# A change to a kernel

A Trainium2 kernel in raw Bass. Each change is traced through the code before it is run; then its result is given, and at the end why.

## The inputs

From the reference program:

~~~python
kernel_name = 'mk_xattn_ffn_d1_seqx_r4_d457e2'
~~~

The reference program's inputs, by name, type and shape:

~~~text
x: float32 [4, 512, 512]
ctx_1024: float32 [4, 512, 256]
L0_xattn_Wq: float32 [128, 256]
L0_xattn_bq: float32 [128]
L0_xattn_Wk: float32 [128, 256]
L0_xattn_bk: float32 [128]
L0_ffn_gate_w: float32 [8, 512]
L0_ffn_w_gate: float32 [8, 512, 352]
L0_ffn_w_up: float32 [8, 512, 352]
L0_ffn_w_down: float32 [8, 352, 512]
L0_ffn_sw_gate: float32 [512, 1408]
L0_ffn_sw_up: float32 [512, 1408]
L0_ffn_sw_down: float32 [1408, 512]
L0_ffn_shared_gate_w: float32 [512, 1]
~~~

## The kernel

This version passes the check below. Parts that the changes do not touch are left out, as marked.

~~~python
from contextlib import ExitStack
import concourse.bass as bass
from concourse import mybir
ALU = mybir.AluOpType
ACT = mybir.ActivationFunctionType
AX = mybir.AxisListType
F32 = mybir.dt.float32
F16 = mybir.dt.float16
BF16 = mybir.dt.bfloat16
P = 128
HI, LO = 0, 1
PAIRS = ((HI, HI), (HI, LO), (LO, HI))
TOP_K = 2
EARLY = 5
AT_POINT = {
    (0, "start"): [("load", 0)],
    (0, "up"): [("ctx", 0)],
    (0, "down"): [("stats1", 0)],
    (1, "gate"): [("ctx", 1)],
    (1, "up"): [("qk", 0)],
    (2, "gate"): [("qk", 1)],
    (2, "up"): [("energy", 0)],
    (2, "down"): [("energy", 1), ("norm1", 0)],
    (3, "gate"): [("energy", 2)],
    (3, "up"): [("energy", 3)],
    (3, "down"): [("x", 0), ("scale", 0)],
    (4, "gate"): [("x", 1)],
    (4, "up"): [("x", 2)],
    (4, "down"): [("x", 3)],
    (5, "gate"): [("attn", 0)],
    (5, "up"): [("attn", 1)],
    (5, "down"): [("attn", 2)],
    (6, "gate"): [("attn", 3)],
    (6, "up"): [("mix", 0)],
    (6, "down"): [("mix", 1)],
    (7, "gate"): [("mix", 2)],
    (7, "up"): [("mix", 3)],
    (7, "down"): [("stats2", 0)],
    (8, "start"): [("norm2", 0)],
    (8, "up"): [("h", 0)],
    (8, "down"): [("h", 1)],
    (9, "gate"): [("h", 2)],
    (9, "up"): [("h", 3)],
    (9, "down"): [("logits", 0)],
    (10, "gate"): [("route", 0)],
}
AT_POINT_FIRST = {
    (0, "gate"): [("mix", 0)],
    (0, "up"): [("mix", 1)],
    (1, "gate"): [("mix", 2)],
    (1, "up"): [("mix", 3)],
    (1, "down"): [("stats2", 0)],
    (2, "down"): [("norm2", 0)],
    (3, "gate"): [("h", 0)],
    (3, "up"): [("h", 1)],
    (3, "down"): [("h", 2)],
    (4, "gate"): [("h", 3)],
    (4, "down"): [("logits", 0)],
    (5, "gate"): [("route", 0)],
}
ROUTE_STEPS = 11
GATE, UP, DOWN = 0, 1, 2
def build_xattn_moe(nc, x, ctx_in, w_q, b_q, w_k, b_k, gate_w, w_gate, w_up, w_down,
                    sw_gate, sw_up, sw_down, shared_gate_w, out, combine_dram):
    B, S, H = x.shape
    C = ctx_in.shape[2]
    E, _, I = w_gate.shape
    IS = sw_gate.shape[1]
    D = w_q.shape[0]
    RT = S // P
    KC = H // P
    CC = C // P
    EG = IS // I
    NG = E // EG + 1
    UT = IS // P
    NL = E + 1
    NC = NG * EG
    assert D == P and S == H and EG * I == IS and UT * P == IS and E % EG == 0
    EPS = 1e-5
    ATT_SCALE = 1024.0
    BORROWED = UT - 4
# ... lines 82 to 90 left out
    def legal(p0, p1):
        while p0 < p1:
            most = {0: 128, 32: 32, 64: 64, 96: 32}[p0]
            yield p0, min(p1, p0 + most)
            p0 = min(p1, p0 + most)
    with ExitStack() as stack:
        def sb(name, shape, dt):
            return stack.enter_context(nc.sbuf_tensor(name, shape, dt))
        def sem(name):
            return stack.enter_context(nc.semaphore(name))
        bank = [stack.enter_context(nc.psum_tensor(f"bank{i}", [P, 512], F32)) for i in range(8)]
        gate_ps, up_ps, out_ps = bank[2], bank[3], bank[4:8]
        def four_banks(b, stage):
            return isinstance(b, int) and (b == 0 or stage not in ("h", "logits")) and stage != "combine"
        def att_bank(b, stage, i):
            if four_banks(b, stage):
                return bank[b * 4 + (2 if stage == "qk" else 0) + i]
            return bank[1] if stage == "combine" else bank[i % 2]
        rows = sb("rows", [P, B * RT * H], F32)
        hT = sb("hT", [P, 2, KC, B * S], F16)
        weights = sb("weights", [P, UT, 2, 3, 512], BF16)
        staging = sb("staging", [P, 2, 3, 512], F32)
        ctx_sb = sb("ctx_sb", [P, RT, C], F32)
        normed = sb("normed", [P, RT, H], F32)
        xnT = sb("xnT", [P, 2, KC, S], F16)
        expo = sb("expo", [P, RT, S], F32)
        combineT = sb("combineT", [NC, S], F32)
        attn_space = sb("attn_space", [P, 2 * RT * S], F16)
        combine_b = sb("combine_b", [P, EG, S], F32)
        prod = sb("prod", [P, 2, S], F32)
        hidden_silu = sb("hidden_silu", [P, 8 * S], BF16)
        hidden = hidden_silu[:, 0:6 * S].rearrange("p (j a s) -> p j a s", j=3, a=2)
        silu_sb = hidden_silu[:, 6 * S:8 * S].bitcast(F32)
        class AttentionPlace:
            def __init__(self, ctx_rows, normed, xnT, expo, attn_space):
                self.ctx_rows, self.normed, self.xnT, self.expo = ctx_rows, normed, xnT, expo
                self.attnT = attn_space.rearrange("p (a t n) -> p a t n", a=2, t=RT)
                front = attn_space.bitcast(F32)
                self.ctxT = front[:, 0:CC * S].rearrange("p (c n) -> p c n", c=CC)
                self.qT = front[:, CC * S:CC * S + S]
                self.kT = front[:, CC * S + S:CC * S + 2 * S]
        own_place = AttentionPlace(ctx_sb[:, :, :], normed[:, :, :], xnT[:, :, :, :], expo[:, :, :],
                                   attn_space[:, :])
        last_tiles = weights[:, BORROWED:UT].rearrange("p j a k u -> p (j a k u)")
        third = 2 * RT * S
        borrowed_place = AttentionPlace(
            prod[:, :, :].rearrange("p a (t c) -> p (a t) c", c=C),
            last_tiles[:, 0:third].bitcast(F32).rearrange("p (t h) -> p t h", t=RT),
            last_tiles[:, third:2 * third].bitcast(F16).rearrange("p (a c s) -> p a c s", a=2, c=KC),
            hidden_silu[:, :].bitcast(F32).rearrange("p (t s) -> p t s", t=RT),
            last_tiles[:, 2 * third:3 * third].bitcast(F16))
        def place(b):
            return borrowed_place if isinstance(b, int) and b == 1 else own_place
        wqk = sb("wqk", [P, 2, C], F32)
        wqkT = sb("wqkT", [P, 2, CC, P], F32)
        bqk = sb("bqk", [P, 2], F32)
        gw_rows = combineT[0:NL, :]
        gw_rest = sb("gw_rest", [P, 2, KC, NL], F32)
        gw3 = sb("gw3", [P, KC, 3, NL], BF16)
        ident = sb("ident", [P, P], F32)
        before = sb("before", [P, E, E], F32)
# ... lines 152 to 159 left out
        inv_sum = sb("inv_sum", [P, RT], F32)
        logits = sb("logits", [P, RT, NL], F32)
        top = sb("top", [P, RT], F32)
        exp_in = sb("exp_in", [P, RT, NL], F32)
        exp_out = sb("exp_out", [P, RT, NL], F32)
        soft_sum = sb("soft_sum", [P, RT], F32)
        soft_inv = sb("soft_inv", [P, RT], F32)
# ... lines 167 to 174 left out
        combine = sb("combine", [P, RT, NC], F32)
# ... lines 176 to 187 left out
        stats_done, aggr_done = [sem("stats_done1"), sem("stats_done2")], [sem("aggr_done1"), sem("aggr_done2")]
        var_ready, rstd_ready = [sem("var_ready1"), sem("var_ready2")], [sem("rstd_ready1"), sem("rstd_ready2")]
        normed_ready = [sem("normed_ready1"), sem("normed_ready2")]
        ctx_turned, x_turned, attn_turned, h_turned = (sem("ctx_turned"), sem("x_turned"),
                                                       sem("attn_turned"), sem("h_turned"))
# ... lines 193 to 199 left out
        hhi_ready, hlo_ready = sem("hhi_ready"), sem("hlo_ready")
        logits_done, logits_read = sem("logits_done"), sem("logits_read")
# ... lines 202 to 204 left out
        gate_done, up_done, down_done = sem("gate_done"), sem("up_done"), sem("down_done")
# ... lines 206 to 208 left out
        PRIME = 1
        def row_tile(b, i):
            return rows[:, bass.ds((b * RT + i) * H, H)]
        block = stack.enter_context(nc.Block())
        @block.sync
        def _(sp):
            rows_t = rows[:, :].rearrange("p (t h) -> p t h", h=H)
            def load_rows(b0, b1, x_sem):
                sp.dma_start(rows_t[:, b0 * RT:b1 * RT, :],
                             x[b0:b1].rearrange("b (t p) h -> p (b t) h", p=P)).then_inc(x_sem, 16)
# ... lines 219 to 238 left out
            def load_group(g):
                for j in range(UT):
                    load_unit_tile(g, j)
            def share_combine(b):
                sp.wait_ge(combineT_ready, b + 1)
                sp.dma_start(combine_dram[:, b * S:(b + 1) * S], combineT[:, :]).then_inc(combine_stored, 16)
                sp.wait_ge(combine_stored, 16 * (b + 1))
            def load_combine(g, t):
                n = g * B + t
                if n:
                    sp.wait_ge(scaled, UT * n)
                for e in range(EG):
                    src = combine_dram[g * EG + e, t * S:(t + 1) * S]
                    sp.dma_start(combine_b[:, e, :], src.partition_broadcast(P)).then_inc(combine_loaded[e], 16)
            sp.dma_start(wqk[:, 0, :], w_q).then_inc(wqk_loaded, 16)
            sp.dma_start(wqk[:, 1, :], w_k).then_inc(wqk_loaded, 16)
# ... lines 255 to 257 left out
            sp.dma_start(gw_rows[0:E, :], gate_w).then_inc(gw_loaded, 16)
            sp.dma_start(gw_rows[E:NL, :], shared_gate_w.rearrange("h a -> a h")).then_inc(gw_loaded, 16)
            sp.dma_start(place(1).ctx_rows, ctx_in[1].rearrange("(t p) c -> p t c", p=P)).then_inc(ctx1_loaded, 16)
            load_rows(1, 2, x1_loaded)
# ... lines 262 to 287 left out
        def _(pool):
# ... lines 289 to 297 left out
            def split_unit_tile(g, j):
# ... lines 299 to 307 left out
                elif j == BORROWED:
                    pool.wait_ge(hlo_ready, KC * 2)
                nc.gpsimd.tensor_copy(weights[:, j, HI, :, :], staging[:, slot, :, :]).then_inc(high_split, 1)
                pool.wait_ge(high_split, g * UT + j + 1)
                nc.gpsimd.tensor_tensor(weights[:, j, LO, :, :], staging[:, slot, :, :], weights[:, j, HI, :, :],
                                        ALU.subtract).then_inc(split, 1)
            def inverse_deviation(which, b):
                pool.wait_ge(var_ready[which], b + 1)
                nc.gpsimd.tensor_tensor(rstd[:, which, :], var_eps[:, which, :], minus_half[:, :],
                                        ALU.pow).then_inc(rstd_ready[which], 1)
# ... lines 318 to 335 left out
        def _(act):
            def load_context(b):
                src = ctx_in[0] if isinstance(b, int) else ctx_in[bass.ds(b, 1)].rearrange("b s c -> (b s) c")
                act.dma_start(ctx_sb[:, :, :], src.rearrange("(t p) c -> p t c", p=P)).then_inc(ctx_loaded, 16)
            def context_turned(b, c):
                act.wait_ge(ctx_turned, CC * b + c + 1)
                nc.scalar.copy(place(b).ctxT[:, c, :], att_bank(b, "ctx", c)[:, :]).then_inc(ctxT_ready, 1)
            def project(b, i):
                act.wait_ge(qk_done, 2 * b + i + 1)
                nc.scalar.activation((place(b).qT, place(b).kT)[i], att_bank(b, "qk", i)[:, :], ACT.Identity,
                                     bias=bqk[:, i:i + 1]).then_inc(qk_ready, 1)
            def exponential(b, n):
                act.wait_ge(max_ready, RT * b + n + 1)
                nc.scalar.activation(place(b).expo[:, n, :], att_bank(b, "energy", n)[:, :], ACT.Exp,
                                     bias=neg_max[:, n:n + 1],
                                     accum_out=exp_sum[:, n:n + 1]).then_inc(exp_done, 1)
            def x_high(b, c):
                act.wait_ge(x_turned, KC * b + c + 1)
                nc.scalar.copy(place(b).xnT[:, HI, c, :], att_bank(b, "x", c)[:, :]).then_inc(xhi_ready, 1)
            def attn_high(b, c):
                act.wait_ge(attn_turned, KC * b + c + 1)
                nc.scalar.copy(place(b).attnT[:, HI, c, :], att_bank(b, "attn", c)[:, :]).then_inc(ahi_ready, 1)
            def h_high(b, c):
                act.wait_ge(h_turned, KC * b + c + 1)
                nc.scalar.copy(hT[:, HI, c, bass.ds(b * S, S)], att_bank(b, "h", c)[:, :]).then_inc(hhi_ready, 1)
            def router_exp(b):
                act.wait_ge(exp_in_ready, b + 1)
                nc.scalar.activation(exp_out[:, :, :], exp_in[:, :, :], ACT.Exp).then_inc(r_exp, 1)
            load_context(0)
            act.wait_ge(wqk_turned, 1)
            nc.scalar.copy(wqkT[:, :, :, :].rearrange("p a c d -> p (a c d)"),
                           bank[4][:, :]).then_inc(wqkT_ready, 1)
            for c in range(CC):
                context_turned(0, c)
# ... lines 370 to 383 left out
                project(1, i)
            for c in range(KC):
                attn_high(0, c)
            for n in range(RT):
                exponential(1, n)
            for c in range(KC):
                x_high(1, c)
            for c in range(KC):
                h_high(0, c)
            for c in range(KC):
                attn_high(1, c)
            router_exp(0)
            def attention(j, point, b):
                for stage, i in (AT_POINT_FIRST if isinstance(b, int) else AT_POINT).get((j, point), ()):
                    if stage == "load":
                        load_context(b)
                    elif stage == "ctx":
                        context_turned(b, i)
                    elif stage == "qk":
                        project(b, i)
                    elif stage == "energy":
                        exponential(b, i)
                    elif stage == "x":
                        x_high(b, i)
                    elif stage == "attn":
                        attn_high(b, i)
                    elif stage == "h":
                        h_high(b, i)
                    elif stage == "logits":
                        router_exp(b)
            def ffn_block(n, b=None):
                def beside(j, point):
                    if b is not None:
                        attention(j, point, b)
                def high_part(j):
                    act.wait_ge(scaled, n * UT + j + 1)
                    act.wait_ge(down_done, n * (UT - 1) + PRIME + max(0, j - 2))
                    nc.scalar.copy(hidden[:, j % 3, HI, :], prod[:, j % 2, :]).then_inc(hid_hi, 1)
                for j in range(UT):
                    beside(j, "start")
                    act.wait_ge(gate_done, n * UT + j + 1)
                    act.wait_ge(prod_ready, n * UT + PRIME + j)
                    nc.scalar.activation(silu_sb[:, :], gate_ps[:, :], ACT.Silu).then_inc(silu_ready, 1)
                    beside(j, "gate")
                    beside(j, "up")
                    if j == 1:
                        high_part(0)
                    if j > 0:
                        high_part(j)
                    beside(j, "down")
            ffn_block(0, 1)
            with act.Fori(1, B - 1) as t:
# ... lines 436 to 439 left out
        def _(dve):
            def statistics(which, b):
                if which == 1:
                    dve.wait_ge(added, RT * b + RT)
                    nc.vector.memset(carrier[:, 1:2], 0.0)
                for i in range(RT):
                    op = nc.vector.bn_stats(stats[:, which, i, :], row_tile(b, i))
                op.then_inc(stats_done[which], 1)
                variance(which, b)
            def variance(which, b):
                dve.wait_ge(stats_done[which], b + 1)
                if isinstance(b, int) and b > 0:
                    dve.wait_ge(normed_ready[which], RT * b)
                nc.vector.memset(carrier[:, 0:1], 0.0)
                for i in range(RT):
                    op = nc.vector.bn_aggr(mean_var[:, which, i, :], stats[:, which, i, :])
                op.then_inc(aggr_done[which], 1)
                dve.wait_ge(aggr_done[which], b + 1)
                nc.vector.tensor_scalar(var_eps[:, which, :], mean_var[:, which, :, 1], EPS, None,
                                        ALU.add).then_inc(var_ready[which], 1)
            def normalize(which, b):
                dve.wait_ge(rstd_ready[which], b + 1)
                for i in range(RT):
                    op = nc.vector.tensor_scalar(place(b).normed[:, i, :], row_tile(b, i), mean_var[:, which, i, 0:1],
                                                 rstd[:, which, i:i + 1], ALU.subtract, ALU.mult)
                    op.then_inc(normed_ready[which], 1)
            def x_low(b, c):
                dve.wait_ge(xhi_ready, KC * b + c + 1)
                nc.vector.tensor_tensor(place(b).xnT[:, LO, c, :], att_bank(b, "x", c)[:, :], place(b).xnT[:, HI, c, :],
                                        ALU.subtract).then_inc(xlo_ready, 1)
            def row_max(b, n):
                dve.wait_ge(energy_done, RT * b + n + 1)
                nc.vector.tensor_reduce(neg_max[:, n:n + 1], att_bank(b, "energy", n)[:, :], AX.X, ALU.max,
                                        negate=True).then_inc(max_ready, 1)
            def scale_attn(b, n):
                one = slice(n, n + 1)
                dve.wait_ge(exp_done, RT * b + n + 1)
                nc.vector.tensor_scalar(sum_scaled[:, one], exp_sum[:, one], 1.0 / ATT_SCALE, None,
                                        ALU.mult).then_inc(sum_ready, 1)
                dve.wait_ge(sum_ready, RT * b + n + 1)
                nc.vector.reciprocal(inv_sum[:, one], sum_scaled[:, one]).then_inc(inv_ready, 1)
                dve.wait_ge(inv_ready, RT * b + n + 1)
                nc.vector.tensor_scalar(place(b).expo[:, n, :], place(b).expo[:, n, :], inv_sum[:, one], None,
                                        ALU.mult).then_inc(attn_ready, 1)
            def attn_low(b, c):
                dve.wait_ge(ahi_ready, KC * b + c + 1)
                nc.vector.tensor_tensor(place(b).attnT[:, LO, c, :], att_bank(b, "attn", c)[:, :], place(b).attnT[:, HI, c, :],
                                        ALU.subtract).then_inc(alo_ready, 1)
            def add_mix(b, i):
                dve.wait_ge(mix_done, RT * b + i + 1)
                nc.vector.scalar_tensor_tensor(out=row_tile(b, i), in0=att_bank(b, "mix", i)[:, :],
                                               scalar=1.0 / ATT_SCALE, in1=row_tile(b, i),
                                               op0=ALU.mult, op1=ALU.add).then_inc(added, 1)
            def h_low(b, c):
                dve.wait_ge(hhi_ready, KC * b + c + 1)
                cols = bass.ds(b * S, S)
                nc.vector.tensor_tensor(hT[:, LO, c, cols], att_bank(b, "h", c)[:, :], hT[:, HI, c, cols],
                                        ALU.subtract).then_inc(hlo_ready, 1)
            def step(op, b, k):
                op.then_inc(r_step, 1)
                dve.wait_ge(r_step, ROUTE_STEPS * b + k)
            def over_tile(a):
                return a[:, :].unsqueeze(2).broadcast_to([P, RT, E])
            def read_logits(b):
                dve.wait_ge(logits_done, b + 1)
                parts = att_bank(b, "logits", 0)[:, 0:RT * 3 * NL].rearrange("p (t a e) -> p t e a", t=RT, a=3)
                nc.vector.tensor_reduce(logits[:, :, :], parts, AX.X, ALU.add).then_inc(logits_read, 1)
                dve.wait_ge(logits_read, b + 1)
                step(nc.vector.tensor_reduce(top[:, :], logits[:, :, 0:E], AX.X, ALU.max), b, 1)
                nc.vector.tensor_scalar(exp_in[:, :, E], logits[:, :, E], -1.0, None, ALU.mult)
                nc.vector.tensor_tensor(exp_in[:, :, 0:E], logits[:, :, 0:E], over_tile(top),
                                        ALU.subtract).then_inc(exp_in_ready, 1)
            def route(b):
                dve.wait_ge(r_exp, b + 1)
                nc.vector.tensor_scalar(gate_den[:, :], exp_out[:, :, E], 1.0, None, ALU.add)
                step(nc.vector.tensor_reduce(soft_sum[:, :], exp_out[:, :, 0:E], AX.X, ALU.add), b, 2)
                nc.vector.reciprocal(gate_val[:, :], gate_den[:, :])
                step(nc.vector.reciprocal(soft_inv[:, :], soft_sum[:, :]), b, 3)
                nc.vector.tensor_copy(combine[:, :, E:NC],
                                      gate_val[:, :].unsqueeze(2).broadcast_to([P, RT, NC - E]))
                step(nc.vector.tensor_tensor(probs[:, :, :], exp_out[:, :, 0:E], over_tile(soft_inv), ALU.mult), b, 4)
                p_other = probs[:, :, :].unsqueeze(2).broadcast_to([P, RT, E, E])
                p_own = probs[:, :, :].unsqueeze(3).broadcast_to([P, RT, E, E])
                nc.vector.tensor_tensor(greater, p_other, p_own, ALU.is_gt)
                step(nc.vector.tensor_tensor(equal, p_other, p_own, ALU.is_equal), b, 5)
                step(nc.vector.tensor_tensor(equal.rearrange("p t e j -> p t (e j)"),
                                             equal.rearrange("p t e j -> p t (e j)"),
                                             before[:, :, :].rearrange("p e j -> p (e j)").unsqueeze(1)
                                             .broadcast_to([P, RT, E * E]), ALU.mult), b, 6)
                step(nc.vector.tensor_tensor(greater.rearrange("p t e j -> p (t e j)"),
                                             greater.rearrange("p t e j -> p (t e j)"),
                                             equal.rearrange("p t e j -> p (t e j)"), ALU.add), b, 7)
                step(nc.vector.tensor_reduce(rank[:, :, :], greater, AX.X, ALU.add), b, 8)
                step(nc.vector.scalar_tensor_tensor(out=rank[:, :, :], in0=rank[:, :, :], scalar=TOP_K - 0.5,
                                                    in1=probs[:, :, :], op0=ALU.is_lt, op1=ALU.mult), b, 9)
                step(nc.vector.tensor_reduce(top_sum[:, :], rank[:, :, :], AX.X, ALU.add), b, 10)
                step(nc.vector.reciprocal(top_inv[:, :], top_sum[:, :]), b, 11)
                nc.vector.tensor_tensor(combine[:, :, 0:E], rank[:, :, :], over_tile(top_inv),
                                        ALU.mult).then_inc(combine_ready, 1)
            def combine_out(b):
                dve.wait_ge(combine_turned, b + 1)
                nc.vector.tensor_copy(combineT[:, :], att_bank(b, "combine", 0)[0:NC, :]).then_inc(combineT_ready, 1)
            dve.sem_inc(silu_ready, PRIME)
            dve.sem_inc(prod_ready, PRIME)
# ... lines 544 to 547 left out
            normalize(0, 0)
            gw_ps = bank[5][:, 0:KC * NL].rearrange("p (k e) -> p k e", k=KC)
            dve.wait_ge(gw_turned, 1)
            nc.vector.tensor_copy(gw3[:, :, 0, :], gw_ps).then_inc(gw_step, 1)
            dve.wait_ge(gw_step, 1)
            nc.vector.tensor_tensor(gw_rest[:, 0, :, :], gw_ps, gw3[:, :, 0, :], ALU.subtract).then_inc(gw_step, 1)
            dve.wait_ge(gw_step, 2)
            nc.vector.tensor_copy(gw3[:, :, 1, :], gw_rest[:, 0, :, :]).then_inc(gw_step, 1)
            dve.wait_ge(gw_step, 3)
            nc.vector.tensor_tensor(gw_rest[:, 1, :, :], gw_rest[:, 0, :, :], gw3[:, :, 1, :],
                                    ALU.subtract).then_inc(gw_step, 1)
            dve.wait_ge(gw_step, 4)
            nc.vector.tensor_copy(gw3[:, :, 2, :], gw_rest[:, 1, :, :]).then_inc(gw_step, 1)
            dve.wait_ge(x1_loaded, 16)
            for i in range(RT):
                op = nc.vector.bn_stats(stats[:, 0, i, :], row_tile(1, i))
            op.then_inc(stats_done[0], 1)
            row_max(0, 0)
            row_max(0, 1)
            variance(0, 1)
            scale_attn(0, 0)
            row_max(0, 2)
            scale_attn(0, 1)
            row_max(0, 3)
            scale_attn(0, 2)
            x_low(0, 0)
            scale_attn(0, 3)
            for c in range(1, KC):
                x_low(0, c)
            normalize(0, 1)
            for c in range(KC):
                attn_low(0, c)
            for n in range(RT):
                row_max(1, n)
            def add_and_measure(i):
                add_mix(0, i)
                dve.wait_ge(added, i + 1)
                return nc.vector.bn_stats(stats[:, 1, i, :], row_tile(0, i))
            for i in range(RT - 1):
                add_and_measure(i)
                scale_attn(1, i)
            add_and_measure(RT - 1).then_inc(stats_done[1], 1)
            variance(1, 0)
            scale_attn(1, RT - 1)
            normalize(1, 0)
            for c in range(KC):
                x_low(1, c)
            for c in range(KC):
                h_low(0, c)
            dve.wait_ge(consts_ready, 3)
            read_logits(0)
            for c in range(KC):
                attn_low(1, c)
            route(0)
            dve.wait_ge(x_rest_loaded, 16)
            def attention(j, point, b):
                for stage, i in (AT_POINT_FIRST if isinstance(b, int) else AT_POINT).get((j, point), ()):
                    if stage == "stats1":
                        statistics(0, b)
                    elif stage == "norm1":
                        normalize(0, b)
                    elif stage == "energy":
                        row_max(b, i)
                    elif stage == "scale":
                        for n in range(RT):
                            scale_attn(b, n)
                    elif stage == "x":
                        x_low(b, i)
                    elif stage == "attn":
                        attn_low(b, i)
                    elif stage == "mix":
                        add_mix(b, i)
                    elif stage == "stats2":
                        statistics(1, b)
                    elif stage == "norm2":
                        normalize(1, b)
                    elif stage == "h":
                        h_low(b, i)
                    elif stage == "logits":
                        read_logits(b)
                    elif stage == "route":
                        route(b)
            def ffn_block(n, t, b=None):
                def beside(j, point):
                    if b is not None:
                        attention(j, point, b)
                def product(j):
                    dve.wait_ge(up_done, n * UT + j + 1)
                    dve.wait_ge(silu_ready, n * UT + PRIME + j + 1)
                    if j > 1:
                        dve.wait_ge(hid_lo, n * UT + j - 1)
                    nc.vector.tensor_tensor(prod[:, j % 2, :], silu_sb[:, :], up_ps[:, :],
                                            ALU.mult).then_inc(prod_ready, 1)
                def scale(j):
                    dve.wait_ge(prod_ready, n * UT + PRIME + j + 1)
                    for p0, p1, e in pieces[j]:
                        if e not in seen:
                            seen.add(e)
                            dve.wait_ge(combine_loaded[e], n * 16 + 16)
                        for a, z in legal(p0, p1):
                            op = nc.vector.tensor_tensor(prod[a:z, j % 2, :], prod[a:z, j % 2, :],
                                                         combine_b[a:z, e, :], ALU.mult)
                    op.then_inc(scaled, 1)
                def low_part(j):
                    dve.wait_ge(hid_hi, n * UT + j + 1)
                    nc.vector.tensor_tensor(hidden[:, j % 3, LO, :], prod[:, j % 2, :], hidden[:, j % 3, HI, :],
                                            ALU.subtract).then_inc(hid_lo, 1)
                seen = set()
                for j in range(UT):
                    beside(j, "start")
                    beside(j, "gate")
                    product(j)
                    if j == 0 and b is not None:
                        combine_out(b - 1)
                    if j == 1:
                        scale(0)
                    if j > 0:
                        scale(j)
                    beside(j, "up")
                    if j == 1:
                        low_part(0)
                    if j > 0:
                        low_part(j)
                    beside(j, "down")
                for i in range(RT):
                    dve.wait_ge(out_done, n * RT + i + 1)
                    nc.vector.tensor_tensor(row_tile(t, i), out_ps[i][:, :], row_tile(t, i),
                                            ALU.add).then_inc(block_summed, 1)
            ffn_block(0, 0, 1)
            with dve.Fori(1, B - 1) as t:
                ffn_block(t, t, t + 1)
            combine_out(B - 1)
            with dve.Fori(B - 1, NG * B) as n:
                ffn_block(n, n % B)
        @block.tensor
        def _(pe):
            def turn_context(b, c):
                if not isinstance(b, int):
                    if c == 0:
                        pe.wait_ge(ctx_loaded, 16 * b)
                    pe.wait_ge((logits_read, combineT_ready)[c], b)
                elif c == 0:
                    pe.wait_ge((ctx_loaded, ctx1_loaded)[b], 16)
                for i in range(RT):
                    op = nc.tensor.transpose(att_bank(b, "ctx", c)[:, i * P:(i + 1) * P],
                                             place(b).ctx_rows[:, i, c * P:(c + 1) * P], ident[:, :])
                op.then_inc(ctx_turned, 1)
            def project(b, i):
                pe.wait_ge(ctxT_ready, CC * b + CC)
                for c in range(CC):
                    op = nc.tensor.matmul(att_bank(b, "qk", i)[:, :], wqkT[:, i, c, :], place(b).ctxT[:, c, :],
                                          start=(c == 0), stop=(c == CC - 1))
                op.then_inc(qk_done, 1)
            def energy(b, n):
                if n == 0:
                    pe.wait_ge(qk_ready, 2 * b + 2)
                elif n >= 2 and not isinstance(b, int):
                    pe.wait_ge(exp_done, RT * b + n - 1)
                nc.tensor.matmul(att_bank(b, "energy", n)[:, :], place(b).qT[:, n * P:(n + 1) * P], place(b).kT,
                                 start=True, stop=True).then_inc(energy_done, 1)
            def turn_x(b, c):
                if c == 0:
                    pe.wait_ge(normed_ready[0], RT * b + RT)
                if isinstance(b, int):
                    pe.wait_ge(exp_done, RT * b + c + 1)
                elif c < 2:
                    pe.wait_ge(exp_done, RT * b + c + 3)
                else:
                    pe.wait_ge(xlo_ready, KC * b + c - 1)
                for i in range(RT):
                    op = nc.tensor.transpose(att_bank(b, "x", c)[:, i * P:(i + 1) * P],
                                             place(b).normed[:, i, c * P:(c + 1) * P], ident[:, :])
                op.then_inc(x_turned, 1)
            def turn_attn(b, c):
                if c == 0:
                    pe.wait_ge(attn_ready, RT * b + RT)
                if isinstance(b, int):
                    pe.wait_ge(xlo_ready, KC * b + c + 1)
                elif c < 2:
                    pe.wait_ge(xlo_ready, KC * b + c + 3)
                else:
                    pe.wait_ge(alo_ready, KC * b + c - 1)
                for m in range(RT):
                    op = nc.tensor.transpose(att_bank(b, "attn", c)[:, m * P:(m + 1) * P],
                                             place(b).expo[:, m, c * P:(c + 1) * P], ident[:, :])
                op.then_inc(attn_turned, 1)
            def mix(b, i):
                if i == 0:
                    pe.wait_ge(xlo_ready, KC * b + KC)
                    pe.wait_ge(alo_ready, RT * b + RT)
                elif i >= 2 and not isinstance(b, int):
                    pe.wait_ge(added, RT * b + i - 1)
                for c in range(KC):
                    for s, (xp, ap) in enumerate(PAIRS):
                        op = nc.tensor.matmul(att_bank(b, "mix", i)[:, :], place(b).xnT[:, xp, c, i * P:(i + 1) * P],
                                              place(b).attnT[:, ap, c, :], start=(c == 0 and s == 0),
                                              stop=(c == KC - 1 and s == len(PAIRS) - 1))
                op.then_inc(mix_done, 1)
            def turn_h(b, c):
                if c == 0:
                    pe.wait_ge(normed_ready[1], RT * b + RT)
                if c >= 2:
                    pe.wait_ge(hlo_ready, KC * b + c - 1)
                elif isinstance(b, int):
                    pe.wait_ge((logits_read, combineT_ready)[c], b)
                for i in range(RT):
                    op = nc.tensor.transpose(att_bank(b, "h", c)[:, i * P:(i + 1) * P],
                                             place(b).normed[:, i, c * P:(c + 1) * P], ident[:, :])
                op.then_inc(h_turned, 1)
            def turn_h_by_rows(b):
                for i in range(RT):
                    pe.wait_ge(normed_ready[1], RT * b + i + 1)
                    for c in range(KC):
                        op = nc.tensor.transpose(att_bank(b, "h", c)[:, i * P:(i + 1) * P],
                                                 place(b).normed[:, i, c * P:(c + 1) * P], ident[:, :])
                        if i == RT - 1:
                            op.then_inc(h_turned, 1)
            def router_logits(b):
                pe.wait_ge(hlo_ready, KC * b + KC)
                for i in range(RT):
                    for c in range(KC):
                        for part in (HI, LO):
                            op = nc.tensor.matmul(att_bank(b, "logits", 0)[:, i * 3 * NL:(i + 1) * 3 * NL],
                                                  hT[:, part, c, bass.ds(b * S + i * P, P)],
                                                  gw3[:, c, :, :].rearrange("p a e -> p (a e)"),
                                                  start=(c == 0 and part == HI), stop=(c == KC - 1 and part == LO))
                op.then_inc(logits_done, 1)
            def turn_combine(b):
                pe.wait_ge(combine_ready, b + 1)
                for i in range(RT):
                    op = nc.tensor.transpose(att_bank(b, "combine", 0)[0:NC, i * P:(i + 1) * P],
                                             combine[:, i, :], ident[:, :])
                op.then_inc(combine_turned, 1)
            pe.wait_ge(consts_ready, 3)
            pe.wait_ge(wqk_loaded, 32)
            for i in range(2):
                for c in range(CC):
                    op = nc.tensor.transpose(bank[4][:, (i * CC + c) * P:(i * CC + c + 1) * P],
                                             wqk[:, i, c * P:(c + 1) * P], ident[:, :])
            op.then_inc(wqk_turned, 1)
# ... lines 788 to 790 left out
            for c in range(KC):
                op = nc.tensor.transpose(bank[5][:, c * NL:(c + 1) * NL], gw_rows[:, c * P:(c + 1) * P],
                                         ident[0:NL, 0:NL])
            op.then_inc(gw_turned, 1)
            pe.wait_ge(wqkT_ready, 1)
# ... lines 796 to 800 left out
            for n in range(RT):
                energy(0, n)
            turn_x(0, 0)
            turn_x(0, 1)
            project(1, 0)
            turn_x(0, 2)
            turn_x(0, 3)
            project(1, 1)
            for c in range(KC):
                turn_attn(0, c)
            for n in range(RT):
                energy(1, n)
            for i in range(RT):
                mix(0, i)
            for c in range(KC):
                turn_x(1, c)
            turn_h_by_rows(0)
            for c in range(KC):
                turn_attn(1, c)
            router_logits(0)
            def attention(j, point, b):
                for stage, i in (AT_POINT_FIRST if isinstance(b, int) else AT_POINT).get((j, point), ()):
                    if stage == "ctx":
                        turn_context(b, i)
                    elif stage == "qk":
                        project(b, i)
                    elif stage == "energy":
                        energy(b, i)
                    elif stage == "x":
                        turn_x(b, i)
                    elif stage == "attn":
                        turn_attn(b, i)
                    elif stage == "mix":
                        mix(b, i)
                    elif stage == "h":
                        turn_h(b, i)
                    elif stage == "logits":
                        router_logits(b)
            def ffn_block(n, g, t, b=None):
                def product(kind, j, ps):
                    for c in range(KC):
                        for s, (wp, hp) in enumerate(PAIRS):
                            op = nc.tensor.matmul(ps[:, :], weights[:, j, wp, kind, c * P:(c + 1) * P],
                                                  hT[:, hp, c, bass.ds(t * S, S)], start=(c == 0 and s == 0),
                                                  stop=(c == KC - 1 and s == len(PAIRS) - 1))
                    return op
                def down(j):
                    pe.wait_ge(hid_lo, n * UT + j + 1)
                    if j == 0:
                        pe.wait_ge(block_summed, n * RT + PRIME)
                        if isinstance(b, int):
                            pe.wait_ge(added, RT * b + RT)
                    for i in range(RT):
                        for s, (hp, wp) in enumerate(PAIRS):
                            op = nc.tensor.matmul(out_ps[i][:, :], hidden[:, j % 3, hp, i * P:(i + 1) * P],
                                                  weights[:, j, wp, DOWN, :], start=(j == 0 and s == 0),
                                                  stop=(j == UT - 1 and s == len(PAIRS) - 1))
                        if j == UT - 1:
                            op.then_inc(out_done, 1)
                    if j < UT - 1:
                        op.then_inc(down_done, 1)
                def beside(j, point):
                    if b is not None:
                        attention(j, point, b)
                for j in range(UT):
                    pe.wait_ge(split, g * UT + j + 1)
                    pe.wait_ge(silu_ready, n * UT + PRIME + j)
                    product(GATE, j, gate_ps).then_inc(gate_done, 1)
                    beside(j, "gate")
                    pe.wait_ge(prod_ready, n * UT + PRIME + j)
                    product(UP, j, up_ps).then_inc(up_done, 1)
                    if j == 0 and b is not None:
                        turn_combine(b - 1)
                    beside(j, "up")
                    if j >= 2:
                        down(j - 2)
                    beside(j, "down")
                for j in range(UT - 2, UT):
                    down(j)
            ffn_block(0, 0, 0, 1)
            with pe.Fori(1, B - 1) as t:
                ffn_block(t, 0, t, t + 1)
            turn_combine(B - 1)
            with pe.Fori(B - 1, NG * B) as n:
                ffn_block(n, n // B, n % B)
_INS = ["x", "ctx_1024", "L0_xattn_Wq", "L0_xattn_bq", "L0_xattn_Wk", "L0_xattn_bk", "L0_ffn_gate_w",
        "L0_ffn_w_gate", "L0_ffn_w_up", "L0_ffn_w_down", "L0_ffn_sw_gate", "L0_ffn_sw_up", "L0_ffn_sw_down",
        "L0_ffn_shared_gate_w"]
def kernel(**inputs):
# ... lines 890 to 894 left out
    for name in _INS:
        a = np.ascontiguousarray(inputs[name])
        arrays[name] = a
        args.append(nc.dram_tensor(name, a.shape, mybir.dt.from_np(a.dtype), kind="ExternalInput").ap())
    shape = inputs["x"].shape
    out = nc.dram_tensor("out", shape, F32, kind="ExternalOutput").ap()
    combine_dram = nc.dram_tensor("combine_dram", (12, shape[0] * shape[1]), F32, kind="Internal").ap()
# ... lines 902 to 905 left out
~~~

## The check

Each version is built for the chip and then run in the instruction-level simulator with its race detector on. The run must end, and the outputs must be finite and agree with the reference within bounds. A version can fail by a data race, a semaphore race, a deadlock, NaN or inf, wrong values, a read of memory that it has not written, or a refusal by the build. The simulator fills memory that was never written with NaN and refuses most reads of bytes that still belong to an earlier tile. The race detector takes semaphore waits and drains, with what follows from them, as order. Queue order serves between TensorE's matmuls and transposes, except in the row-tile case below; on another engine it does not order a compute instruction's write after an earlier compute instruction's read, whatever the distance. It also counts as data races, when nothing orders them, two engines on one PSUM bank and 32-partition quadrant, reads included; two matmuls from different row tiles of one tiling mode into one bank and quadrant; and two Pool instructions in which different Q7 cores both read or both write the same 16 partitions, the cores being counted from each operand's start partition. A wait on an engine's compute instruction covers its earlier compute instructions. Most reads of SBUF or PSUM bytes last written under another tensor's name are refused, padding included.

## Change 1, to the kernel above

~~~diff
--- before.py
+++ after.py
@@ -14,7 +14,7 @@
 EARLY = 5
 AT_POINT = {
     (0, "start"): [("load", 0)],
-    (0, "up"): [("ctx", 0)],
+    (0, "up"): [("combine", 0), ("ctx", 0)],
     (0, "down"): [("stats1", 0)],
     (1, "gate"): [("ctx", 1)],
     (1, "up"): [("qk", 0)],
@@ -41,22 +41,22 @@
     (8, "down"): [("h", 1)],
     (9, "gate"): [("h", 2)],
     (9, "up"): [("h", 3)],
-    (9, "down"): [("logits", 0)],
-    (10, "gate"): [("route", 0)],
+    (10, "up"): [("logits", 0)],
+    (10, "down"): [("route", 0)],
 }
 AT_POINT_FIRST = {
-    (0, "gate"): [("mix", 0)],
-    (0, "up"): [("mix", 1)],
-    (1, "gate"): [("mix", 2)],
-    (1, "up"): [("mix", 3)],
-    (1, "down"): [("stats2", 0)],
-    (2, "down"): [("norm2", 0)],
-    (3, "gate"): [("h", 0)],
-    (3, "up"): [("h", 1)],
-    (3, "down"): [("h", 2)],
-    (4, "gate"): [("h", 3)],
-    (4, "down"): [("logits", 0)],
-    (5, "gate"): [("route", 0)],
+    (0, "gate"): [("logits_before", 0), ("attn", 0), ("attn", 1), ("attn", 2), ("attn", 3)],
+    (1, "gate"): [("combine", 0), ("mix", 0)],
+    (1, "up"): [("mix", 1), ("mix", 2)],
+    (2, "gate"): [("mix", 3)],
+    (2, "up"): [("stats2", 0)],
+    (3, "gate"): [("norm2", 0)],
+    (3, "up"): [("h", 0)],
+    (3, "down"): [("h", 1)],
+    (4, "gate"): [("h", 2)],
+    (4, "up"): [("h", 3)],
+    (5, "up"): [("logits", 0)],
+    (5, "down"): [("route", 0)],
 }
 ROUTE_STEPS = 11
 GATE, UP, DOWN = 0, 1, 2
@@ -117,10 +117,9 @@
         combineT = sb("combineT", [NC, S], F32)
         attn_space = sb("attn_space", [P, 2 * RT * S], F16)
         combine_b = sb("combine_b", [P, EG, S], F32)
+        silu_sb = sb("silu_sb", [P, S], F32)
         prod = sb("prod", [P, 2, S], F32)
-        hidden_silu = sb("hidden_silu", [P, 8 * S], BF16)
-        hidden = hidden_silu[:, 0:6 * S].rearrange("p (j a s) -> p j a s", j=3, a=2)
-        silu_sb = hidden_silu[:, 6 * S:8 * S].bitcast(F32)
+        hidden = sb("hidden", [P, 3, 2, S], BF16)
         class AttentionPlace:
             def __init__(self, ctx_rows, normed, xnT, expo, attn_space):
                 self.ctx_rows, self.normed, self.xnT, self.expo = ctx_rows, normed, xnT, expo
@@ -137,7 +136,7 @@
             prod[:, :, :].rearrange("p a (t c) -> p (a t) c", c=C),
             last_tiles[:, 0:third].bitcast(F32).rearrange("p (t h) -> p t h", t=RT),
             last_tiles[:, third:2 * third].bitcast(F16).rearrange("p (a c s) -> p a c s", a=2, c=KC),
-            hidden_silu[:, :].bitcast(F32).rearrange("p (t s) -> p t s", t=RT),
+            combine_b[:, :, :],
             last_tiles[:, 2 * third:3 * third].bitcast(F16))
         def place(b):
             return borrowed_place if isinstance(b, int) and b == 1 else own_place
@@ -390,9 +389,6 @@
                 x_high(1, c)
             for c in range(KC):
                 h_high(0, c)
-            for c in range(KC):
-                attn_high(1, c)
-            router_exp(0)
             def attention(j, point, b):
                 for stage, i in (AT_POINT_FIRST if isinstance(b, int) else AT_POINT).get((j, point), ()):
                     if stage == "load":
@@ -411,6 +407,8 @@
                         h_high(b, i)
                     elif stage == "logits":
                         router_exp(b)
+                    elif stage == "logits_before":
+                        router_exp(b - 1)
             def ffn_block(n, b=None):
                 def beside(j, point):
                     if b is not None:
@@ -574,31 +572,32 @@
             scale_attn(0, 3)
             for c in range(1, KC):
                 x_low(0, c)
-            normalize(0, 1)
             for c in range(KC):
                 attn_low(0, c)
-            for n in range(RT):
-                row_max(1, n)
+            normalize(0, 1)
+            row_max(1, 0)
+            row_max(1, 1)
             def add_and_measure(i):
                 add_mix(0, i)
                 dve.wait_ge(added, i + 1)
                 return nc.vector.bn_stats(stats[:, 1, i, :], row_tile(0, i))
-            for i in range(RT - 1):
-                add_and_measure(i)
-                scale_attn(1, i)
-            add_and_measure(RT - 1).then_inc(stats_done[1], 1)
+            add_and_measure(0)
+            scale_attn(1, 0)
+            add_and_measure(1)
+            scale_attn(1, 1)
+            add_and_measure(2)
+            add_and_measure(3).then_inc(stats_done[1], 1)
             variance(1, 0)
-            scale_attn(1, RT - 1)
+            row_max(1, 2)
+            row_max(1, 3)
             normalize(1, 0)
+            scale_attn(1, 2)
+            scale_attn(1, 3)
+            for c in range(KC):
+                h_low(0, c)
             for c in range(KC):
                 x_low(1, c)
-            for c in range(KC):
-                h_low(0, c)
             dve.wait_ge(consts_ready, 3)
-            read_logits(0)
-            for c in range(KC):
-                attn_low(1, c)
-            route(0)
             dve.wait_ge(x_rest_loaded, 16)
             def attention(j, point, b):
                 for stage, i in (AT_POINT_FIRST if isinstance(b, int) else AT_POINT).get((j, point), ()):
@@ -625,6 +624,11 @@
                         h_low(b, i)
                     elif stage == "logits":
                         read_logits(b)
+                    elif stage == "logits_before":
+                        read_logits(b - 1)
+                        route(b - 1)
+                    elif stage == "combine":
+                        combine_out(b - 1)
                     elif stage == "route":
                         route(b)
             def ffn_block(n, t, b=None):
@@ -657,8 +661,6 @@
                     beside(j, "start")
                     beside(j, "gate")
                     product(j)
-                    if j == 0 and b is not None:
-                        combine_out(b - 1)
                     if j == 1:
                         scale(0)
                     if j > 0:
@@ -762,15 +764,17 @@
                                                  place(b).normed[:, i, c * P:(c + 1) * P], ident[:, :])
                         if i == RT - 1:
                             op.then_inc(h_turned, 1)
+            LOGIT_STEPS = KC * RT * 2
+            def logits_product(b, k):
+                c, i, part = k // (RT * 2), k // 2 % RT, k % 2
+                return nc.tensor.matmul(att_bank(b, "logits", 0)[:, i * 3 * NL:(i + 1) * 3 * NL],
+                                        hT[:, part, c, bass.ds(b * S + i * P, P)],
+                                        gw3[:, c, :, :].rearrange("p a e -> p (a e)"),
+                                        start=(c == 0 and part == HI), stop=(c == KC - 1 and part == LO))
             def router_logits(b):
                 pe.wait_ge(hlo_ready, KC * b + KC)
-                for i in range(RT):
-                    for c in range(KC):
-                        for part in (HI, LO):
-                            op = nc.tensor.matmul(att_bank(b, "logits", 0)[:, i * 3 * NL:(i + 1) * 3 * NL],
-                                                  hT[:, part, c, bass.ds(b * S + i * P, P)],
-                                                  gw3[:, c, :, :].rearrange("p a e -> p (a e)"),
-                                                  start=(c == 0 and part == HI), stop=(c == KC - 1 and part == LO))
+                for k in range(LOGIT_STEPS):
+                    op = logits_product(b, k)
                 op.then_inc(logits_done, 1)
             def turn_combine(b):
                 pe.wait_ge(combine_ready, b + 1)
@@ -808,16 +812,15 @@
             project(1, 1)
             for c in range(KC):
                 turn_attn(0, c)
-            for n in range(RT):
-                energy(1, n)
+            energy(1, 0)
+            energy(1, 1)
             for i in range(RT):
                 mix(0, i)
+            energy(1, 2)
+            energy(1, 3)
             for c in range(KC):
                 turn_x(1, c)
             turn_h_by_rows(0)
-            for c in range(KC):
-                turn_attn(1, c)
-            router_logits(0)
             def attention(j, point, b):
                 for stage, i in (AT_POINT_FIRST if isinstance(b, int) else AT_POINT).get((j, point), ()):
                     if stage == "ctx":
@@ -834,17 +837,35 @@
                         mix(b, i)
                     elif stage == "h":
                         turn_h(b, i)
-                    elif stage == "logits":
+                    elif stage == "logits" and isinstance(b, int):
                         router_logits(b)
+                    elif stage == "logits_before":
+                        router_logits(b - 1)
+                    elif stage == "combine":
+                        turn_combine(b - 1)
             def ffn_block(n, g, t, b=None):
-                def product(kind, j, ps):
+                spread = b is not None and not isinstance(b, int)
+                def logits_between(first, k):
+                    if spread and first is not None and first + k < LOGIT_STEPS:
+                        if first + k == 0:
+                            pe.wait_ge(hlo_ready, KC * b + 3)
+                        elif k == 0:
+                            pe.wait_ge(hlo_ready, KC * b + KC)
+                        op = logits_product(b, first + k)
+                        if first + k == LOGIT_STEPS - 1:
+                            op.then_inc(logits_done, 1)
+                def product(kind, j, ps, logits_from=None):
                     for c in range(KC):
+                        if j == 0 and kind == GATE and isinstance(b, int):
+                            pe.wait_ge(hlo_ready, c + 1)
                         for s, (wp, hp) in enumerate(PAIRS):
                             op = nc.tensor.matmul(ps[:, :], weights[:, j, wp, kind, c * P:(c + 1) * P],
                                                   hT[:, hp, c, bass.ds(t * S, S)], start=(c == 0 and s == 0),
                                                   stop=(c == KC - 1 and s == len(PAIRS) - 1))
+                            if c < KC - 1 or s < len(PAIRS) - 1:
+                                logits_between(logits_from, c * len(PAIRS) + s)
                     return op
-                def down(j):
+                def down(j, logits_from=None):
                     pe.wait_ge(hid_lo, n * UT + j + 1)
                     if j == 0:
                         pe.wait_ge(block_summed, n * RT + PRIME)
@@ -855,6 +876,8 @@
                             op = nc.tensor.matmul(out_ps[i][:, :], hidden[:, j % 3, hp, i * P:(i + 1) * P],
                                                   weights[:, j, wp, DOWN, :], start=(j == 0 and s == 0),
                                                   stop=(j == UT - 1 and s == len(PAIRS) - 1))
+                            if i < RT - 1 or s < len(PAIRS) - 1:
+                                logits_between(logits_from, i * len(PAIRS) + s)
                         if j == UT - 1:
                             op.then_inc(out_done, 1)
                     if j < UT - 1:
@@ -865,15 +888,14 @@
                 for j in range(UT):
                     pe.wait_ge(split, g * UT + j + 1)
                     pe.wait_ge(silu_ready, n * UT + PRIME + j)
-                    product(GATE, j, gate_ps).then_inc(gate_done, 1)
+                    last = j == UT - 1
+                    product(GATE, j, gate_ps, 11 if last else None).then_inc(gate_done, 1)
                     beside(j, "gate")
                     pe.wait_ge(prod_ready, n * UT + PRIME + j)
-                    product(UP, j, up_ps).then_inc(up_done, 1)
-                    if j == 0 and b is not None:
-                        turn_combine(b - 1)
+                    product(UP, j, up_ps, 22 if last else None).then_inc(up_done, 1)
                     beside(j, "up")
                     if j >= 2:
-                        down(j - 2)
+                        down(j - 2, 0 if j == UT - 2 else None)
                     beside(j, "down")
                 for j in range(UT - 2, UT):
                     down(j)
~~~

### Trace

1. Hunks in diff order.
   - `AT_POINT`: `combine` moves in at (0,"up"); `logits`/`route` move to (10,"up") and (10,"down").
   - `AT_POINT_FIRST`: gains `logits_before`, four `attn` stages and `combine`; later stages shift.
   - `silu_sb`, `hidden`: become separate tensors. The borrowed `expo` becomes `combine_b`.
   - ACT: `attn_high(1, c)` and `router_exp(0)` leave the prologue; `logits_before` is added.
   - DVE: prologue reordered (`row_max`, `scale_attn`, `h_low`, `x_low`). `read_logits(0)`, `attn_low(1)` and `route(0)` move into the first block; `combine_out` becomes a stage.
   - PE: `logits_product(b, k)` reorders the logit matmuls. `energy(1, 2..3)` moves behind `mix(0)`. `turn_attn(1)` and `router_logits(0)` leave the prologue.
   - PE `ffn_block`: logits interleave in `down`, GATE and UP; the first GATE gains `hlo_ready` waits per `c`; `turn_combine` becomes a stage.

2. Sizes. `combine_dram` has 12 rows, so NC = E + EG = 12. `combine_b[:, :, :]` now serves as an RT = 4 deep `expo`, so EG = 4, E = 8, NL = 9. Stage points run to j = 10 and `LOGIT_STEPS` = 4·4·2 = 32, split 11 + 11 + 10, which fits UT = 11 and BORROWED = 7.

3. Is the borrowed `expo` in `combine_b` overwritten by a combine load too early? The last reads are the four `turn_attn(1, c)` on PE at (0,"gate"). `turn_combine(0)` follows on PE at (1,"gate"), then `combine_out(0)`, and `share_combine(0)` waits on `combineT_ready`. The printed order of SP's calls is partly left out, but a load of block 0's combine values must follow that store. As to shape, [P, 4, 512] F32 matches `[:, n, :]`. Nothing is found here.

4. Does the DVE prologue deadlock? `row_max(1, 2)` needs `energy(1, 2)`, which PE issues after `mix(0, 0..3)`. The mixes need `alo_ready` 4, and `attn_low(0, c)` now precedes everything else for batch 1. `energy(1, n)` with b = 1 as an int has no `exp_done` wait and uses banks 4 to 7. ACT runs `exponential(1, 0..3)`, then `x_high(1)`, then `h_high(0)`. DVE reaches `scale_attn(1, 3)` without depending on `h_low`, then does `h_low(0)`, which needs `h_high(0)`. ACT reaches that after `x_high(1)`, which needs `turn_x(1)`; that needs `normed_ready[0]` = 8 and `exp_done` = 5..8. No cycle appears.

5. Removed block in the PE prologue: `router_logits(0)` began with `pe.wait_ge(hlo_ready, KC * b + KC)`, that is `hlo_ready` ≥ 4, before the first block's GATE product. What did that wait protect? `att_bank(0, "h", c)` takes the four-bank path, `bank[b * 4 + ... + i]`, so c = 0..3 lie in banks 0, 1, 2, 3. `gate_ps` is `bank[2]` and `up_ps` is `bank[3]`. The old wait therefore also covered the readers of bank 2.

6. Waits in the new first GATE, run with n = 0, j = 0, b = 1:
   - `pe.wait_ge(split, 1)`: the weight split of tile 0. Part of `split_unit_tile` is left out; its printed `hlo_ready` wait is in the branch `elif j == BORROWED`, j = 7, so it does not apply to tile 0 there.
   - `pe.wait_ge(silu_ready, 0 + PRIME + 0)` = 1, met by `dve.sem_inc(silu_ready, PRIME)` before the prologue.
   - `pe.wait_ge(hlo_ready, c + 1)` = 1 at c = 0.
   
   Then `nc.tensor.matmul(ps[:, :], ...)` writes bank 2, all 128 partitions, with `start=True`.

7. Who still reads bank 2 at that point? `hlo_ready` = 1 means that `h_low(0, 0)` finished, and with it `h_high(0, 0)`. `h_high(0, 2)` on ACT reads `att_bank(0, "h", 2)` = bank 2, and `h_low(0, 2)` on DVE reads the same bank, two instructions after the one that PE waited on. PE asks for `hlo_ready` ≥ 3 only at c = 2, after six matmuls into bank 2.

8. Can another chain order them? PE's only instructions between `turn_h_by_rows(0)` and the GATE matmul are the three waits above. The transposes set `h_turned`, which orders them before ACT's reads, but nothing carries back from `h_high(0, 2)` or `h_low(0, 2)`. ACT may have finished its copy early, but `h_low(0, 2)` always comes later on DVE than `h_low(0, 0)`, with no edge to PE. The Trainium skill's PSUM page states that a TensorE write and a VectorE or ScalarE read on one bank × quadrant is a collision, and the matmul also overwrites the transposed h chunk 2. The suspicion holds on every schedule.

9. Bank 3 for completeness: UP comes after the whole GATE, whose c = 3 wait is `hlo_ready` ≥ 4, so `h_low(0, 3)` is done. That bank is closed.

10. `logits_product`: k = 0..7 has c = 0 with i = 0..3, then c = 1 begins. All four i use columns i·27.. of one bank, bank 0, in 108 columns. `start=(c == 0 and part == HI)` fires at k = 0, 2, 4, 6. By the Trainium skill's PSUM page, each start clears the written bits of the whole bank × quadrants. After k = 6 the bits of i = 0..2 are clear, so k = 8, 10, 12 overwrite their c = 0 partial sums. Only i = 3 keeps its sum. The logits of three row tiles out of four lack 128 of 512 contraction rows, in every batch, and on a chip finite wrong routing would follow. In the old order each i completed before the next start.

11. Interleaved logits, waits: in the dynamic loop the first step waits `KC * b + 3`, which covers the bank 0 read of h chunk 2; chunk 3's data is waited for at k = 11. `logits_done` is set at k = 31 in the last UP, before DVE's (10,"up") stage. The counts close.

12. Ranking. Two faults exist. The bank 2 conflict in the first GATE is unordered on every schedule and is met before `router_logits(0)` runs at (0,"gate"), so the wrong logits come later. The forecast is a data race on PSUM bank 2 between PE's first GATE matmuls and the readers of h chunk 2.

Verdict before the run: it fails with a data race (chance of passing: 2 in 100).

### Result

The version failed with a data race.

~~~text
PsumBankConflict: PSUM bank conflict (core 0): PE WRITE(bank2) and the earlier Activation READ(bank2) both use PSUM bank 2, partitions 0-31, and nothing orders them: the earlier instruction is Activation instruction #33 and engine PE is only synchronized with Activation instructions through #31.
Prior Instruction I-557 : ACT TensorCopy wait:S[h_turned]>=3 out=[dt.float16@hT_set+4096:[[16384, 128], [1, 512]]] in=[dt.float32@bank2_set:[[512, 128], [1, 512]]]  update:S[hhi_ready]++1
Current Instruction I-2159 :  PE Matmult wait:S[hlo_ready]>=1 out=[dt.float32@bank2_set:[[512, 128], [1, 512]]] in=[dt.float16@hT_set:[[16384, 128], [1, 512]], dt.bfloat16@weights_set:[[33792, 128], [1, 128]]] start_tensor_calc=True stop_tensor_calc=False tile_size=(128, 128) tile_position=(0, 0) 
~~~

## Trying a fix

Step 7 holds: Activation #33, waiting `h_turned` >= 3, is `h_high(0, 2)` reading bank 2; PE's `hlo_ready` >= 1 covers only through #31. The first GATE write needs count 3. Step 10's repeated starts are mended too: only k = 0 may clear bank 0's bits.

~~~diff
--- before.py
+++ after.py
@@ -771,5 +771,5 @@
                                         hT[:, part, c, bass.ds(b * S + i * P, P)],
                                         gw3[:, c, :, :].rearrange("p a e -> p (a e)"),
-                                        start=(c == 0 and part == HI), stop=(c == KC - 1 and part == LO))
+                                        start=(k == 0), stop=(c == KC - 1 and part == LO))
             def router_logits(b):
                 pe.wait_ge(hlo_ready, KC * b + KC)
@@ -858,5 +858,5 @@
                     for c in range(KC):
                         if j == 0 and kind == GATE and isinstance(b, int):
-                            pe.wait_ge(hlo_ready, c + 1)
+                            pe.wait_ge(hlo_ready, max(3, c + 1))
                         for s, (wp, hp) in enumerate(PAIRS):
                             op = nc.tensor.matmul(ps[:, :], weights[:, j, wp, kind, c * P:(c + 1) * P],
~~~

Count 3 orders both readers of bank 2 before the first GATE write; chunk 3 is still awaited at c = 3. `h_low(0, c)` needs nothing from GATE, so no cycle arises. One start at k = 0 clears bank 0's bits, so each later column range first overwrites and then adds through c = 3. No space is added. The main risk is an order in left-out SP or Pool lines that the first race hid. Chance of passing: 85 in 100.

The patched version stopped with an error in the simulator.

~~~text
RuntimeError: I-2201: start=False matmul into bank0 outside an open accumulation group in that PSUM bank (none started, already stopped, or the data belongs to another group): missing start=True?
~~~

### A second try, on top of the first

The first fault is gone: the bank 2 conflict is not reported again, and the new message names bank 0. The first try's patch fell short at the logits: it merged the starts but left four stops. `stop=(c == KC - 1 and part == LO)` holds at k = 25, 27, 29 and 31. The first GATE matmul is I-2159; with twelve matmuls and, if separate waits take numbers, three waits inside and one in `router_logits(0)`, k = 0 is likely I-2175 and k = 26 I-2201. That is the first matmul after the stop at k = 25: `start=False` in a group already stopped. Change 1's order, with c outside i, made the four column ranges overlap in time. One start needs one stop, at `LOGIT_STEPS - 1`, which keeps the spread over `down`, GATE and UP.

~~~diff
--- before.py
+++ after.py
@@ -771,5 +771,5 @@
                                         hT[:, part, c, bass.ds(b * S + i * P, P)],
                                         gw3[:, c, :, :].rearrange("p a e -> p (a e)"),
-                                        start=(k == 0), stop=(c == KC - 1 and part == LO))
+                                        start=(k == 0), stop=(k == LOGIT_STEPS - 1))
             def router_logits(b):
                 pe.wait_ge(hlo_ready, KC * b + KC)
~~~

The 32 logit matmuls become one group in bank 0, opened at k = 0 and closed at k = 31, where `logits_done` is raised. Matmuls interleaved with them write banks 2 to 7, and DVE reads bank 0 only after that count. The sums stay the same. What remains is that the inferred numbering is wrong, or that a later ordering fault in left-out lines was hidden by this stop. Chance of passing: 86 in 100.

The patched version passed the check.

The pass confirms the two patches together, not on a chip. The wait hunk cures the race without excess order, since chunk 2's last reader raises `hlo_ready` to 3; it gives up starting GATE on chunks 0 and 1 before that. The single start follows the written-bit rule, though no run tested it alone. The single stop meets the simulator's group rule. The instruction count behind k = 26 rested on an assumed numbering of waits. The logits stay spread.

## Why change 1 failed

The deciding rule is in the check and in the Trainium skill's PSUM page: two engines must not use one bank and quadrant unordered, reads included. Before change 1, `router_logits(0)` stood ahead of the first block, and its `pe.wait_ge(hlo_ready, KC * b + KC)`, a wait for 4, held PE until every h bank had been read.

The logits have a rule of their own. By the same page, a start clears the written bits of the whole bank in the quadrants written, so groups that overlap in time in one bank and quadrant may have only the first start. The second run shows that the simulator also refuses a `start=False` matmul outside an open group of that bank, so the last matmul carries the stop. By the page, the stop flag has no observable effect on the chip, so the second try by itself only quiets the simulator; the wait and the single start of the first try are what matter on a chip.

A chip would be exposed to the race too: the page reports wrong data from such collisions, and the matmul overwrites chunk 2 before its readers are known to be done. The pair on a chip is not run.

The trace in hindsight. The forecast was right. Steps 5 to 8 decided it: the removed wait for 4, bank 2 as `gate_ps`, and the new wait for 1. The message names `h_high(0, 2)`, a reader that step 7 listed.

Step 4 is false in "`attn_low(0, c)` now precedes everything else for batch 1": `bn_stats` on `row_tile(1, i)` and `variance(0, 1)` come earlier on DVE; its no-cycle finding does not depend on this.

Step 10's arithmetic holds: starts at k = 0, 2, 4, 6 leave row tiles 0 to 2 without the c = 0 sum. That fault was not run alone, because the first try already removed the repeated starts; whether the simulator would have given wrong values or refused a matmul is therefore not shown. The patched version has one start and one stop in the same order of k.

Step 3 rested on left-out SP lines, step 6 partly on left-out `split_unit_tile`.

To carry over. When a full-count wait moves behind a matmul and is replaced by per-chunk waits, list which PSUM bank each chunk occupies and check that the waits ahead of the first write to a bank, with what follows from them, cover every earlier reader of that bank in the quadrants written. When matmuls of several column ranges in one bank are interleaved, check the start and stop flags over the whole bank.
